# A change to a kernel

A Trainium2 kernel in raw Bass. Each change is traced through the code before it is run; then its result is given, and at the end why.

## The inputs

From the reference program:

~~~python
kernel_name = 'mk_sandwich_d1_jaxref_r4_043234'
_drawn_inputs = setup_inputs
def setup_inputs(seed: int=0):
    np.random.seed(seed)
    _w = jnp.asarray
    def _L0_attn_setup():
        import jax, jax.numpy as jnp
        import numpy as np
        D_MODEL = 256
        N_HEADS = 32
        HEAD_DIM = D_MODEL // N_HEADS
        EPS = 1e-05
        key = jax.random.key(seed)
        ks = jax.random.split(key, 6)
        B, S = (2, 512)
        scale = 1.0 / np.sqrt(D_MODEL)
        return {'x': jax.random.normal(ks[0], (B, S, D_MODEL), dtype=jnp.float32), 'Wqkv_w': jax.random.normal(ks[1], (3 * D_MODEL, D_MODEL), dtype=jnp.float32) * scale, 'Wqkv_b': jax.random.normal(ks[2], (3 * D_MODEL,), dtype=jnp.float32) * 0.01, 'gn_w': jnp.ones((D_MODEL,), dtype=jnp.float32), 'gn_b': jnp.zeros((D_MODEL,), dtype=jnp.float32), 'out_w': jax.random.normal(ks[3], (D_MODEL, D_MODEL), dtype=jnp.float32) * scale, 'out_b': jax.random.normal(ks[4], (D_MODEL,), dtype=jnp.float32) * 0.01}
    _L0_attn_in = _L0_attn_setup()
    def _L0_ffn_setup():
        import jax, jax.numpy as jnp
        import numpy as np
        TOP_K = 2
        def _ffn(x, gw, uw, dw):
            return jax.nn.silu(x @ gw.T) * (x @ uw.T) @ dw.T
        key = jax.random.key(seed)
        ks = jax.random.split(key, 8)
        w = lambda k, shape: jax.random.normal(k, shape, jnp.float32) * 0.02
        return dict(x=jax.random.normal(ks[0], (4, 512, 256), jnp.float32), gate_w=w(ks[1], (8, 256)), expert_gate=w(ks[2], (8, 704, 256)), expert_up=w(ks[3], (8, 704, 256)), expert_down=w(ks[4], (8, 256, 704)), shared_gate=w(ks[5], (704, 256)), shared_up=w(ks[6], (704, 256)), shared_down=w(ks[7], (256, 704)))
    _L0_ffn_in = _L0_ffn_setup()
    _d = {'L0_attn_x': _L0_attn_in['x'], 'L0_attn_Wqkv_w': _L0_attn_in['Wqkv_w'], 'L0_attn_Wqkv_b': _L0_attn_in['Wqkv_b'], 'L0_attn_gn_w': _L0_attn_in['gn_w'], 'L0_attn_gn_b': _L0_attn_in['gn_b'], 'L0_attn_out_w': _L0_attn_in['out_w'], 'L0_attn_out_b': _L0_attn_in['out_b'], 'L0_ffn_gate_w': _L0_ffn_in['gate_w'], 'L0_ffn_expert_gate': _L0_ffn_in['expert_gate'], 'L0_ffn_expert_up': _L0_ffn_in['expert_up'], 'L0_ffn_expert_down': _L0_ffn_in['expert_down'], 'L0_ffn_shared_gate': _L0_ffn_in['shared_gate'], 'L0_ffn_shared_up': _L0_ffn_in['shared_up'], 'L0_ffn_shared_down': _L0_ffn_in['shared_down']}
    _x0 = _d['L0_attn_x']
    _d['L0_attn_x'] = jax.random.normal(jax.random.fold_in(jax.random.key(seed), 1), (8, 512, 256), dtype=_x0.dtype)
    del _x0
    return _d
def setup_inputs(seed=0):
    import zlib
    import numpy as np
    out = dict(_drawn_inputs(seed))
    spreads = {'L0_attn_gn_w': (1.0, 0.2), 'L0_attn_gn_b': (0.0, 0.1)}
    factors = {}
    for name, (base, spread) in spreads.items():
        noise = np.random.default_rng([zlib.crc32(name.encode()), seed]).standard_normal(out[name].shape)
        drawn = base * np.exp(spread * noise) if base else spread * noise
        out[name] = jnp.asarray(drawn.astype(out[name].dtype))
    for name, factor in factors.items():
        out[name] = (out[name] * factor).astype(out[name].dtype)
    return out
~~~

## The kernel

This version passes the check below. Parts that the changes do not touch are left out, as marked.

~~~python
from contextlib import ExitStack
import concourse.bass as bass
from concourse import mybir
F32 = mybir.dt.float32
F16 = mybir.dt.float16
I32 = mybir.dt.int32
BF16 = mybir.dt.bfloat16
ALU = mybir.AluOpType
ACT = mybir.ActivationFunctionType
AX = mybir.AxisListType
P = 128
B, S, D = 8, 512, 256
HD = 8
TOK = B * S
NT = S // P
KD = D // P
E = 8
F = 704
FC = 6
GU = 2 * F
GJ = GU // P
TW = 256
TT = TW // P
NTILE = 2 * TOK // TW + E - 1
NCOL = NTILE * TT
NTB = TOK // P
EPS = 1e-5
X_SCALE = 2.0 ** 11
SLOT_GU = 2 * KD * GU
SLOT_DN = FC * 2 * D
NSLOT = E + 1
ORDER = [("G", 0), ("ln1_stats",), ("H", 0), ("ctx",), ("G", 1), ("ctx_out",), ("channel_stats",), ("H", 1), ("G", 2), ("group_mean",), ("H", 2),
# ... lines 33 to 39 left out
FIRST_HALF = ("ln1_stats", "ln1_apply", "turn1", "turn1_out", "q", "q_out", "kv", "kv_out", "state", "state_out")
LAST_ORDER = [("G", 0), ("ctx",), ("H", 0), ("route_probs", 0), ("ctx_out",), ("G", 1), ("channel_stats",), ("H", 1), ("G", 2), ("group_mean",),
# ... lines 42 to 47 left out
TAIL = [("G", 0), ("G", 1), ("H", 0), ("H", 1), ("G", 2), ("D", 0), ("route_top1", 1), ("H", 2), ("route_top2", 1), ("D", 1), ("prep_max", 0),
# ... lines 49 to 55 left out
KV_USES = [10, 11, 12, 13]
NA = 3
USES_FIRST = [TURN1, TURN1 + 1, QU, QU + 1] + KV_USES + [STATE]
USES_SECOND = [CTX, CTX + 1, GMEAN, GVAR, OUT, OUT + 1, TURN2, TURN2 + 1, LOGIT]
TERMS = [(k, hw, hx) for k in range(KD) for hw, hx in ((0, 0), (0, 1), (1, 0))]
def uses(b):
    first = USES_FIRST if not isinstance(b, int) or b < B - 1 else []
    second = USES_SECOND if not isinstance(b, int) or b >= 0 else []
    return sorted(first + second)
def build(nc, x_in, gu_in, dn_in, wqkv_in, wout_in, cols_in, rows_in, out):
    xf = x_in.rearrange("b s d -> (b s) d")
    of = out.rearrange("b s d -> (b s) d")
    with ExitStack() as ctx:
        def sb(name, cols, dt=F32, parts=P):
            return ctx.enter_context(nc.sbuf_tensor(name, [parts, cols], dt))
        def sem(name):
            return ctx.enter_context(nc.semaphore(name))
        xn2_d = nc.dram_tensor("xn2_d", (TOK, D + E), F32, kind="Internal").ap()
        x2_d = nc.dram_tensor("x2_d", (TOK, D), F32, kind="Internal").ap()
        acc_d = nc.dram_tensor("acc_d", (TOK + P, D), F32, kind="Internal").ap()
        wgu = sb("wgu", NSLOT * SLOT_GU, F16)
# ... lines 77 to 119 left out
        pw = sb("pw", 8)
# ... lines 121 to 129 left out
        stg_gu, stg_dn = wgu[:, E * SLOT_GU:].bitcast(F32), wdn[:, E * SLOT_DN:].bitcast(F32)
        last_gu, last_dn = att[:, 0:KD * GU], att[:, KD * GU:KD * GU + FC * D]
        def rt(n):
            return attw[:, 256 * n:256 * n + 256]
        r_p, r_t, r_o1, r_o2, r_m, r_c, r_s, r_x = (rt(n) for n in range(8))
        PART = ((0, NTB - NT), (NTB - NT, NTB))
        def part_of(a, n, per=E):
            return a[:, PART[n][0] * per:PART[n][1] * per]
        OHB = 4
# ... lines 139 to 146 left out
        GB = 4
        NGRP = B // GB
        y_rows = wdn[:, 0:B * 2048].bitcast(F32).rearrange("p (n t d) -> p n t d", n=B, t=NT)
        x2_rows = wgu[:, 0:B * 2048].bitcast(F32).rearrange("p (n t d) -> p n t d", n=B, t=NT)
        def rows_of(arr, g, r):
            return arr[:, bass.ds(GB * g + r, 1)].rearrange("p n t d -> p (n t) d")
        ps = [ctx.enter_context(nc.psum_tensor(f"ps{i}", [P, 512], F32)) for i in range(8)]
# ... lines 154 to 188 left out
        ctxn_made = sem("ctxn_made")
        nmr_made = sem("nmr_made")
        o_scaled = sem("o_scaled")
        xhl_made = sem("xhl_made")
        hi_x_made = sem("hi_x_made")
        logits_made = sem("logits_made")
        mx_made = sem("mx_made")
        diag_half = sem("diag_half")
        diag_made = sem("diag_made")
        max_spread = sem("max_spread")
        max_read = sem("max_read")
        scale_made = sem("scale_made")
        prep_hi = sem("prep_hi")
        prep_lo = sem("prep_lo")
        gu_done = sem("gu_done")
        silu_made = sem("silu_made")
        h_made = sem("h_made")
        hi_made = sem("hi_made")
        lo_made = sem("lo_made")
        dn_done = sem("dn_done")
        y_made = sem("y_made")
        y_stored = sem("y_stored")
        rt_link = sem("rt_link")
        diff_made = sem("diff_made")
        exp_made = sem("exp_made")
# ... lines 214 to 242 left out
        out_stored = sem("out_stored")
        def wait(eng, s, value):
            if not (isinstance(value, int) and value <= 0):
                eng.wait_ge(s, value)
        def slot_gu(slot, h, k, j, n=1):
            return wgu[:, bass.ds(slot * SLOT_GU + ((h * KD + k) * GJ + j) * P, n * P)]
        def slot_dn(slot, c, h):
            return wdn[:, bass.ds(slot * SLOT_DN + (h * FC + c) * D, D)]
        def piece_of(slot, h, n):
            if n < KD:
                at = slot * SLOT_GU + (h * KD + n) * GU
                return wgu[:, at:at + GU]
            at = slot * SLOT_DN + (h * FC + (n - KD) * FC // 2) * D
            return wdn[:, at:at + FC // 2 * D]
        def staged(gu, dn, n):
            return gu[:, n * GU:(n + 1) * GU] if n < KD else dn[:, (n - KD) * FC // 2 * D:(n - KD + 1) * FC // 2 * D]
        def scale_of(slot, n, lo=0, hi=P):
            return sc[lo:hi, bass.ds(slot * 4 + n, 1)]
        def passed(eng):
            eng.sem_inc(wait_passed, 1)
        READ = {LOGIT: (logits_made, 1, 1), STATE: (state_made, 1, 1), GMEAN: (gmean_made, 1, 1), GVAR: (gvar_made, 1, 1)}
# ... lines 264 to 266 left out
        def y_bank(u, tt):
            return (y_ps, att_ps)[u][tt][:, 0:D]
        def att_bank(n):
            return att_ps[n % NA]
        def bank_ready(pe, b, n):
            here = [m for m in uses(b) if m < n and m % NA == n % NA]
            back = [m for m in uses(b - 1) if m % NA == n % NA] if b > 0 or not here and b >= 0 else []
            if not here and not back:
                return
            rnd, m = (b, here[-1]) if here else (b - 1, back[-1])
            s, per, count = READ[m]
            pe.wait_ge(s, (rnd + 1 if m in USES_FIRST else rnd) * per + count)
        def use_done(eng, b, n):
            before = 0 if isinstance(b, int) and b < 0 else len(USES_FIRST) + b * (len(USES_FIRST) + len(USES_SECOND))
            eng.wait_ge(att_done, before + uses(b).index(n) + 1)
        def steps(b):
            if isinstance(b, int) and b == B - 1:
                yield from LAST_ORDER
                return
            for step in ORDER:
                kind = step[0]
                if isinstance(b, int) and b < 0 and kind not in FIRST_HALF or isinstance(b, int) and b == 0 and kind in ("G", "D", "H"):
                    continue
                yield step
        def xg_ps(r):
            return ps[6 + r][:, :].rearrange("p (k s) -> p k s", k=KD)
        NG = 4
        block = ctx.enter_context(nc.Block())
        @block.sync
        def _(sp):
            def load_x(b):
                sp.dma_start(xn, xf[bass.ds(b * S, S), :].rearrange("(t p) d -> p t d", p=P)).then_inc(x_loaded, 16)
# ... lines 299 to 302 left out
            sp.dma_start(attw[:, 2048:2816], rows_in.rearrange("(o n) -> o n", o=1).to_broadcast([P, 3 * D])).then_inc(setup_loaded, 16)
            def load_stage(s, gu, dn):
                sp.dma_start(gu, gu_in[s]).then_inc(stage_loaded, 16)
                sp.dma_start(dn, dn_in[s]).then_inc(stage_loaded, 16)
            def stage_slot(s):
                sp.wait_ge(prep_lo, s * NG)
                load_stage(s, stg_gu, stg_dn)
            def batch(b):
                if not isinstance(b, int) or b > 0:
                    sp.wait_ge(xn2_stored, b * 16)
                    use_done(sp, b - 1, TURN2 + 1)
                sp.dma_start(xres, xf[bass.ds(b * S, S), :].rearrange("(t p) d -> p t d", p=P)).then_inc(xres_loaded, 16)
                sp.wait_ge(x2_made, b + 1)
                sp.dma_start(x2_d[bass.ds(b * S, S), :].rearrange("(t p) d -> p t d", p=P), xres).then_inc(x2_stored, 16)
                if not isinstance(b, int) or b > 0:
                    store_shared(2 * b - 2)
                sp.wait_ge(xn2_made, b + 1)
                sp.dma_start(xn2_d[bass.ds(b * S, S), 0:D].rearrange("(t p) d -> p t d", p=P), xres).then_inc(xn2_stored, 16)
                if not isinstance(b, int) or b < B - 1:
                    if not isinstance(b, int) or b < B - 2:
                        use_done(sp, b, STATE)
                        load_x(b + 2)
                    stage_slot(b + 1)
                if not isinstance(b, int) or b > 0:
                    store_shared(2 * b - 1)
            def store_shared(t):
                sp.wait_ge(y_made, (t + 3) * TT)
                sp.dma_start(acc_d[bass.ds(t * TW, TW), :].rearrange("(t p) d -> p t d", p=P),
                             ysb[:, :].rearrange("p (t d) -> p t d", t=TT)).then_inc(y_stored, 16)
# ... lines 332 to 341 left out
            sp.wait_ge(logits_made, B)
            sp.wait_ge(prep_lo, E * NG)
            load_stage(E, last_gu, last_dn)
            sp.wait_ge(comb_made, 2)
# ... lines 346 to 348 left out
            def load_rows(arr, src, loaded, flying):
                for n in range(B):
                    if n >= flying:
                        sp.wait_ge(loaded[(n - flying) % GB], 16 * ((n - flying) // GB + 1))
                    sp.dma_start(arr[:, n], src[n * S:(n + 1) * S, :].rearrange("(t p) d -> p t d", p=P)).then_inc(loaded[n % GB], 16)
# ... lines 354 to 363 left out
        def _(pool):
# ... lines 365 to 371 left out
            g.iota(iota_i, pattern=[[1, P]], base=0, channel_multiplier=0).then_inc(link_p, 1)
            pool.wait_ge(link_p, 7)
            g.affine_select(out=ident[:, :], in_=ident[:, :], compare_op=ALU.not_equal, fill=1.0, base=0,
                            pattern=[[-1, P]], channel_multiplier=1).then_inc(const_made, 1)
            g.affine_select(out=upper[:, :], in_=upper[:, :], compare_op=ALU.is_gt, fill=0.0, base=0,
                            pattern=[[1, P]], channel_multiplier=-1).then_inc(const_made, 1)
            m3 = mask[:, :].rearrange("p (h c) -> p h c", c=HD)
            g.affine_select(out=m3, in_=m3, compare_op=ALU.is_ge, fill=0.0, base=0,
                            pattern=[[-HD, P // HD], [0, HD]], channel_multiplier=1).then_inc(link_p, 1)
            pool.wait_ge(link_p, 8)
            g.affine_select(out=m3, in_=m3, compare_op=ALU.is_ge, fill=0.0, base=HD - 1,
                            pattern=[[HD, P // HD], [0, HD]], channel_multiplier=-1).then_inc(const_made, 1)
            g.tensor_copy(iota16[:, :], iota_i).then_inc(const_made, 1)
            g.iota(lohi_i[:, 0:NTB], pattern=[[P, NTB]], base=0, channel_multiplier=1).then_inc(link_p, 1)
            g.iota(posi[:, 0:E], pattern=[[-1, E]], base=E, channel_multiplier=0).then_inc(link_p, 1)
            pool.wait_ge(link_p, 10)
            g.tensor_copy(tokf[:, :], lohi_i[:, 0:NTB]).then_inc(const_made, 1)
            g.tensor_copy(rev[:, :], posi[:, 0:E]).then_inc(const_made, 1)
            def root(n, b, cols):
                pool.wait_ge(ve_made[n], b + 1)
                g.tensor_tensor(rstd[n][:, 0:cols], ve[n][:, 0:cols], mhalf[:, 0:cols], ALU.pow).then_inc(rstd_made[n], 1)
            def batch(b):
                for step in steps(b):
                    if step[0] == "ln1_stats":
                        root(LN1, b + 1, NT)
                    if step[0] == "ctx_norm":
                        root(GN, b, KD)
                    if step[0] == "lno_stats":
                        root(LNO, b, NT)
                    if step[0] == "x2":
                        root(LN2, b, NT)
            batch(-1)
            batch(0)
            for b in range(1, B):
                batch(b)
            for step in TAIL:
                if step[0] == "one_hots":
                    pool.wait_ge(remainders_made, 1)
                    for h in range(1, OHB):
                        j = OHB * step[1] + h
                        wait(pool, onehot_used, j - OHB + 1)
                        for m in range(2):
                            n = m * NTB + j
                            ins = g.tensor_scalar(oh_lo[:, h, m, :], iota16[:, :], lof[:, n:n + 1], None, ALU.is_equal)
                        ins.then_inc(onehot_lo_made, 1)
            pool.wait_ge(idx_made, 2)
            pool.wait_ge(xn2_stored, B * 16)
            pool.wait_ge(comb_stored, 16)
            def gather_x(i, r, first):
                if not first:
                    pool.wait_ge(xg_turned, i - 1)
                    pool.wait_ge(yw_made, i - 1)
                    pool.wait_ge(xg_loaded[r], 16 * (i - r))
                g.tensor_copy(idxc[:, 2 * r:2 * r + 2], idx[:, bass.ds(i * TT, TT)]).then_inc(idxc_made, 1)
                pool.wait_ge(idxc_made, i + 1)
                passed(pool)
                for t in range(TT):
                    g.indirect_dma_start(xg[:, r, t, :], None, xn2_d[:, :],
                                         bass.IndirectOffsetOnAxis(ap=idxc[:, 2 * r + t:2 * r + t + 1], axis=0)).then_inc(xg_loaded[r], 16)
            def scatter(i, r, ahead=True):
                pool.wait_ge(y_made, (2 * B + i + 3) * TT)
                g.tensor_copy(idxc[:, 4:6], idx_s[:, bass.ds(i * TT, TT)]).then_inc(idxs_made, 1)
                pool.wait_ge(idxs_made, i + 1)
                passed(pool)
                for t in range(TT):
                    g.indirect_dma_start(acc_d, bass.IndirectOffsetOnAxis(ap=idxc[:, 4 + t:5 + t], axis=0), ysb[:, t * D:(t + 1) * D], None,
                                         compute_op=ALU.add).then_inc(scattered, 16)
                    if t == 0 and ahead:
                        gather_x(i + 3, r, False)
                    pool.wait_ge(scattered, 16 * (TT * i + t + 1))
                    passed(pool)
                pool.sem_inc(y_added, 1)
            gather_x(0, 0, True)
            gather_x(1, 1, True)
            pool.wait_ge(y_stored, 16 * (2 * B + 1))
            pool.wait_ge(spare_rows, 16)
            gather_x(2, 0, False)
            with pool.Fori(0, (NTILE - 3) // 2) as pair:
# ... lines 450 to 453 left out
            with pool.Fori(0, NGRP) as k:
                for r in range(GB):
                    pool.wait_ge(x2_loaded[r], 16 * (k + 1))
                    pool.wait_ge(cmb_norm, NT * (GB * k + r + 1))
                    passed(pool)
                    g.tensor_tensor(rows_of(x2_rows, k, r), rows_of(x2_rows, k, r), rows_of(y_rows, k, r), ALU.add).then_inc(out_made, 1)
        @block.scalar
        def _(act):
# ... lines 462 to 467 left out
            for lo, hi in ((0, D), (D, 3 * D)):
                a.activation(wqkvT[:, 0, :, lo:hi], early[:, :, lo:hi], ACT.Copy, scale=colv[:, 6:7]).then_inc(w_hi_made, 1)
            act.wait_ge(setup_loaded, 48)
            def gate_up(t, c, slot):
                q = t * FC + c
                act.wait_ge(gu_done, q + 1)
                passed(act)
                if c < FC - 1:
                    a.activation(silu[:, c % 2 * TW:(c % 2 + 1) * TW], gu_ps[c % 2][:, 0:TW], ACT.Silu,
                                 scale=scale_of(slot, 0)).then_inc(silu_made, 1)
                else:
                    a.activation(silu[64:P, TW:2 * TW], gu_ps[1][0:64, 0:TW], ACT.Silu,
                                 scale=scale_of(slot, 0, 0, 64)).then_inc(silu_made, 1)
            def hidden_hi(t, c):
                q = t * FC + c
                act.wait_ge(h_made, q + 3)
                act.wait_ge(dn_done, q + 1)
                h = hf[:, c % 2 * TW:(c % 2 + 1) * TW]
                o = hT[:, c * 2 * TW:c * 2 * TW + TW]
                if c < FC - 1:
                    a.copy(o, h).then_inc(hi_made, 1)
                else:
                    a.copy(o[0:64], h[64:P])
                    a.copy(o[64:P], h[64:P]).then_inc(hi_made, 1)
            def y_out(t, u, slot, routed=None):
                act.wait_ge(dn_done, FC + (t + 1) * FC)
                if routed is None:
                    act.wait_ge(y_stored, 16 * (t + 1))
                else:
                    act.wait_ge(y_added, routed + 1)
                    act.wait_ge(yw_made, routed + 1)
                passed(act)
                for tt in range(TT):
                    by = scale_of(slot, 2) if routed is None else yw[:, TT * u + tt:TT * u + tt + 1]
                    ins = a.activation(ysb[:, tt * D:(tt + 1) * D], y_bank(u, tt), ACT.Copy, scale=by)
                    ins.then_inc(y_made, 1)
            def ffn_step(kind, n, t0, slot):
                t, c = t0 + n // FC, n % FC
                if kind == "H":
                    gate_up(t, c, slot)
                    if n > 0:
                        hidden_hi(t0 + (n - 1) // FC, (n - 1) % FC)
                    if n == 2 * FC - 1:
                        hidden_hi(t, c)
                elif kind == "D" and c == FC - 1:
                    y_out(t, 0, slot)
            def prep(s, n, gu, dn):
                act.wait_ge(scale_made, s + 1)
                wait(act, prep_lo, s * NG)
                a.activation(piece_of(s, 0, n), staged(gu, dn, n), ACT.Copy, scale=pw[:, 4 + n // KD:5 + n // KD]).then_inc(prep_hi, 1)
            def route_probs(n):
                act.wait_ge(diff_made, n + 1)
                a.activation(part_of(r_p, n), part_of(r_t, n), ACT.Exp).then_inc(exp_made, 1)
            def batch(b):
                for step in steps(b):
                    kind = step[0]
                    if kind in "GDH":
                        ffn_step(kind, step[1], 2 * b - 2, 0)
                    if kind == "route_probs":
                        route_probs(step[1])
                    if kind == "turn1_out":
                        for k in range(KD):
                            use_done(act, b, TURN1 + k)
                            a.activation(xq[:, 0, k, :], att_bank(TURN1 + k)[:, :], ACT.Copy, scale=X_SCALE).then_inc(xq_hi, 1)
                    if kind == "q_out":
                        for m in range(KD):
                            use_done(act, b, QU + m)
                            a.activation(qT[:, m, :], att_bank(QU + m)[:, :], ACT.Identity, bias=colv[:, m:m + 1],
                                         scale=colv[:, 7:8]).then_inc(q_made, 1)
                    if kind == "ctx_out":
                        for m in range(KD):
                            use_done(act, b, CTX + m)
                            a.copy(qT[:, m, :], att_bank(CTX + m)[:, :]).then_inc(ctx_made, 1)
                    if kind == "prep":
                        prep(b, step[1], stg_gu, stg_dn)
                    if kind == "lno_apply":
                        act.wait_ge(nmr_made, b + 1)
                        for t in range(NT):
                            a.activation(orow[:, t, :], orow[:, t, :], ACT.Identity, bias=nmr[:, t:t + 1], scale=rstd[LNO][:, t:t + 1]).then_inc(o_scaled, 1)
                    if kind == "turn2_out":
                        use_done(act, b, TURN2)
                        a.copy(xT[:, 0, :], att_bank(TURN2)[:, :]).then_inc(xT2a_made, 1)
                    if kind == "xhl":
                        act.wait_ge(xT2a_made, b + 1)
                        act.wait_ge(xT2b_made, b + 1)
                        for k in range(KD):
                            if k == 0:
                                wait(act, gu_done, 2 * FC * b)
                            a.activation(xhl_v[:, 0, k, :], xT[:, k, :], ACT.Copy, scale=X_SCALE).then_inc(hi_x_made, 1)
                    if kind == "logits_out":
                        use_done(act, b, LOGIT)
                        a.copy(logits[:, bass.ds(b * NT * E, NT * E)], att_bank(LOGIT)[:, 0:NT * E]).then_inc(logits_made, 1)
            batch(-1)
            batch(0)
# ... lines 562 to 569 left out
            def turned_x(i, r):
                act.wait_ge(xg_turned, i + 1)
                a.activation(xt16[:, r, 0], xg_ps(r), ACT.Copy, scale=X_SCALE).then_inc(xt_hi, 1)
            def routed(i, r, slot, before, turn=True):
                t = 2 * B + i
# ... lines 575 to 606 left out
            def deviation(g, r):
                act.wait_ge(cmb_ve, GB * g + r + 1)
                a.activation(cmb_dev[r], ve[r][:, :], ACT.Sqrt).then_inc(cmb_sd, 1)
            def scaling(g, r):
                act.wait_ge(cmb_nmr, GB * g + r + 1)
                passed(act)
                rows = rows_of(y_rows, g, r)
                for t in range(NT):
                    a.activation(rows[:, t, :], rows[:, t, :], ACT.Identity, bias=cmb_shift[r][:, t:t + 1],
                                 scale=rstd[r][:, t:t + 1]).then_inc(cmb_norm, 1)
            with act.Fori(0, NGRP) as g:
                for r in range(GB):
# ... lines 619 to 621 left out
        def _(pe):
# ... lines 623 to 625 left out
            def gate_up(t, c, slot, x, x_sem, x_count):
                q = t * FC + c
                if c == 0:
                    pe.wait_ge(x_sem, x_count)
                pe.wait_ge(h_made, q + 1)
                halves = ((c, 0), (5 + c, TW)) if c < FC - 1 else ((GJ - 1, 0),)
                for j, at in halves:
                    o = gu_ps[c % 2][:, at:at + TW]
                    for n, (k, hw, hx) in enumerate(TERMS):
                        ins = te.matmul(o, slot_gu(slot, hw, k, j), x(hx, k), start=(n == 0), stop=(n == len(TERMS) - 1))
                ins.then_inc(gu_done, 1)
            def down(t, u, c, slot, tiles_out=2):
                q = t * FC + c
                if c == 0:
                    pe.wait_ge(y_made, (t + tiles_out) * TT)
                pe.wait_ge(lo_made, q + 3)
                for tt in range(TT):
                    def h(hl):
                        at = (c * 2 + hl) * TW + tt * P
                        return hT[:, at:at + P]
                    pairs = ((0, 0), (0, 1), (1, 0)) if c < FC - 1 else ((0, 0), (0, 1))
                    for n, (hh, hw) in enumerate(pairs):
                        ins = te.matmul(y_bank(u, tt), h(hh), slot_dn(slot, c, hw), start=(c == 0 and n == 0),
                                        stop=(c == FC - 1 and n == 1))
                ins.then_inc(dn_done, 1)
            def ffn_step(kind, n, t0, b):
                t, c = t0 + n // FC, n % FC
                if kind == "G":
                    u = n // FC
                    gate_up(t, c, 0, lambda h, k: xhl_v[:, h, k, u * TW:(u + 1) * TW], xhl_made, b * KD)
                elif kind == "D":
                    down(t, 0, c, 0)
            def spread(s):
                pe.wait_ge(diag_made, s + 2)
                wait(pe, max_read, s + 1)
                te.matmul(max_ps[:, 0:2 * P], ones16[:, :], diag[:, :], start=True, stop=True).then_inc(max_spread, 1)
            def turn(b, n, rows, made, count):
                pe.wait_ge(made, count)
                for k in range(KD):
                    bank_ready(pe, b, n + k)
                    for t in range(NT):
                        ins = te.transpose(att_bank(n + k)[:, t * P:(t + 1) * P], rows[:, t, k * P:(k + 1) * P], ident[:, :])
                    ins.then_inc(att_done, 1)
# ... lines 669 to 741 left out
            for step in TAIL:
# ... lines 743 to 752 left out
                if kind == "invert":
                    for h in range(OHB):
                        j = OHB * step[1] + h
                        pe.wait_ge(onehot_made, j + 1)
                        wait(pe, onehot_lo_made, (OHB - 1) * step[1] + h)
                        for m in range(2):
                            ins = te.matmul(att_ps[1][:, 0:80], oh_lo[:, h, m, :], oh_hi[:, h, m, :], start=(j == 0 and m == 0), stop=(j == NTB - 1 and m == 1))
                        ins.then_inc(onehot_used, 1)
            pe.wait_ge(eid_made, 1)
            def turn_x(i, r, first):
                pe.wait_ge(xg_loaded[r], 16 * (i + 2 - r))
                if not first:
                    pe.wait_ge(xt_lo, i - 1)
                for k in range(KD):
                    for t in range(TT):
                        ins = te.transpose(xg_ps(r)[:, k, t * P:(t + 1) * P], xg[:, r, t, k * P:(k + 1) * P], ident[:, :])
                ins.then_inc(xg_turned, 1)
            def routed(i, r, slot, before, turn=True, later=None):
                t = 2 * B + i
                def gu(c):
                    gate_up(t, c, slot, lambda h, k: xt16[:, r, h, k, :], xt_lo, i + 1)
# ... lines 774 to 792 left out
            def expert_of(i):
                return pe.value_load(eid[0:1, bass.ds(i, 1)], min_val=1, max_val=E)
# ... lines 795 to 815 left out
        def _(dve):
# ... lines 817 to 819 left out
            def weight_scale():
# ... lines 821 to 828 left out
                dve.wait_ge(max_read, 1)
                v.tensor_scalar(pw[:, 0:1], mxa[:, 0:1], 2.0 ** -30, None, ALU.max).then_inc(setup_link, 1)
                dve.wait_ge(setup_link, 2)
                v.tensor_scalar(pw[:, 2:3].bitcast(I32), pw[:, 0:1].bitcast(I32), 0x7F800000, None, ALU.bitwise_and).then_inc(setup_link, 1)
                dve.wait_ge(setup_link, 3)
                v.reciprocal(pw[:, 0:1], pw[:, 2:3]).then_inc(setup_link, 1)
                dve.wait_ge(setup_link, 4)
                v.tensor_scalar(colv[:, 6:7], pw[:, 0:1], 2.0 ** 14, None, ALU.mult)
                v.tensor_scalar(colv[:, 7:8], pw[:, 2:3], 2.0 ** -14 / X_SCALE, None, ALU.mult).then_inc(wscale_made, 1)
                dve.wait_ge(wscale_made, 1)
            def weight_lo():
                for n, (lo, hi) in enumerate(((0, D), (D, 3 * D))):
                    dve.wait_ge(w_hi_made, n + 1)
                    v.scalar_tensor_tensor(out=wqkvT[:, 1, :, lo:hi], in0=early[:, :, lo:hi], scalar=colv[:, 6:7], in1=wqkvT[:, 0, :, lo:hi],
                                           op0=ALU.mult, op1=ALU.subtract).then_inc(w_lo_made, 1)
                dve.wait_ge(setup_loaded, 48)
                dve.wait_ge(const_made, 6)
            L_FIRST, L_SECOND, L_PREP = 2, 9, 4
            links = [0]
            def linked(ins, base):
                ins.then_inc(link_v, 1)
                links[0] += 1
                dve.wait_ge(link_v, base + links[0])
            def link_base(b):
                return 0 if isinstance(b, int) and b < 0 else L_FIRST + b * (L_FIRST + L_SECOND + L_PREP)
            def stats(src, b, n, base):
                for t in range(NT):
                    ins = v.bn_stats(st6[n][:, 6 * t:6 * t + 6], src[:, t, :])
                linked(ins, base)
                for t in range(NT):
                    ins = v.bn_aggr(mv[n][:, 2 * t:2 * t + 2], st6[n][:, 6 * t:6 * t + 6])
                linked(ins, base)
                v.tensor_scalar(ve[n][:, :], mv[n].rearrange("p (t s) -> p t s", s=2)[:, :, 1], EPS, None, ALU.add).then_inc(ve_made[n], 1)
            def normalise(rows, n):
                for t in range(NT):
                    ins = v.tensor_scalar(rows[:, t, :], rows[:, t, :], mv[n][:, 2 * t:2 * t + 1], rstd[n][:, t:t + 1], ALU.subtract, ALU.mult)
                return ins
            def gate_up(t, c, slot):
                q = t * FC + c
                dve.wait_ge(silu_made, q + 1)
                dve.wait_ge(lo_made, q + 1)
                lo = 0 if c < FC - 1 else 64
                up = gu_ps[c % 2][:, TW:2 * TW] if c < FC - 1 else gu_ps[1][64:P, 0:TW]
                v.scalar_tensor_tensor(out=hf[lo:P, c % 2 * TW:(c % 2 + 1) * TW], in0=up, scalar=scale_of(slot, 1, lo, P),
                                       in1=silu[lo:P, c % 2 * TW:(c % 2 + 1) * TW], op0=ALU.mult, op1=ALU.mult).then_inc(h_made, 1)
            def hidden_lo(t, c):
                q = t * FC + c
                dve.wait_ge(hi_made, q + 1)
                h = hf[:, c % 2 * TW:(c % 2 + 1) * TW]
                hi = hT[:, c * 2 * TW:c * 2 * TW + TW]
                if c < FC - 1:
                    lo = hT[:, c * 2 * TW + TW:(c + 1) * 2 * TW]
                    v.tensor_tensor(lo, h, hi, ALU.subtract).then_inc(lo_made, 1)
                else:
                    v.tensor_tensor(hi[64:P], h[64:P], hi[64:P], ALU.subtract).then_inc(lo_made, 1)
            def ffn_step(kind, n, t0, slot):
                if kind == "H":
                    gate_up(t0 + n // FC, n % FC, slot)
                    if n > 0:
                        hidden_lo(t0 + (n - 1) // FC, (n - 1) % FC)
                    if n == 2 * FC - 1:
                        hidden_lo(t0 + n // FC, n % FC)
            def prep_max(s, n, gu, dn):
                dve.wait_ge(stage_loaded, 32 * (s + 1))
                part = staged(gu, dn, n) if n < KD else dn
                v.tensor_reduce(mx[:, n:n + 1], part, AX.X, ALU.max, apply_absolute_value=True).then_inc(mx_made, 1)
            def prep_diag(s):
                dve.wait_ge(mx_made, 3 * s + 3)
                dve.wait_ge(max_spread, s + 1)
                v.tensor_scalar(diag[:, 0:P], ident[:, :], mx[:, 0:1], None, ALU.mult).then_inc(diag_half, 1)
                v.tensor_scalar(diag[:, P:2 * P], ident[:, :], mx[:, 2:3], None, ALU.mult)
                dve.wait_ge(diag_half, s + 1)
                v.scalar_tensor_tensor(out=diag[:, 0:P], in0=ident[:, :], scalar=mx[:, 1:2], in1=diag[:, 0:P], op0=ALU.mult, op1=ALU.max).then_inc(diag_made, 1)
            def prep_scale(s, base):
                dve.wait_ge(max_spread, s + 2)
                wait(dve, prep_lo, s * NG)
                def l2(ins):
                    linked(ins, base)
                v.tensor_reduce(mxa[:, 0:2], max_ps[:, 0:2 * P].rearrange("p (a n) -> p a n", a=2), AX.X, ALU.max).then_inc(max_read, 1)
                dve.wait_ge(max_read, s + 2)
                l2(v.tensor_scalar(pw[:, 0:2], mxa[:, 0:2], 2.0 ** -30, None, ALU.max))
                l2(v.tensor_scalar(pw[:, 2:4].bitcast(I32), pw[:, 0:2].bitcast(I32), 0x7F800000, None, ALU.bitwise_and))
                l2(v.reciprocal(pw[:, 0:2], pw[:, 2:4]))
                v.tensor_scalar(pw[:, 4:6], pw[:, 0:2], 2.0 ** 14, None, ALU.mult)
                v.tensor_scalar(scale_of(s, 0), pw[:, 2:3], 2.0 ** -14 / X_SCALE, None, ALU.mult)
                v.tensor_scalar(scale_of(s, 1), pw[:, 0:1], 2.0 ** -17 / X_SCALE, None, ALU.mult)
                l2(v.scalar_tensor_tensor(out=pw[:, 6:7], in0=pw[:, 2:3], scalar=pw[:, 2:3], in1=pw[:, 3:4], op0=ALU.mult, op1=ALU.mult))
                v.tensor_scalar(scale_of(s, 2), pw[:, 6:7], 2.0 ** -11, None, ALU.mult).then_inc(scale_made, 1)
            def prep(s, n, gu, dn):
                dve.wait_ge(prep_hi, s * NG + n + 1)
                v.scalar_tensor_tensor(out=piece_of(s, 1, n), in0=staged(gu, dn, n), scalar=pw[:, 4 + n // KD:5 + n // KD], in1=piece_of(s, 0, n),
                                       op0=ALU.mult, op1=ALU.subtract).then_inc(prep_lo, 1)
            rlinks = [0]
            def rl(ins):
                ins.then_inc(rt_link, 1)
                rlinks[0] += 1
                dve.wait_ge(rt_link, rlinks[0])
            def te8(a):
                return a.rearrange("p (t e) -> p t e", e=E)
            def by_tile(a):
                return a.rearrange("p (t o) -> p t o", o=1).to_broadcast([P, a.shape[-1], E])
            ends, tiles, tiles_i, base_, n255 = (small[:, 128 + 8 * n:136 + 8 * n] for n in range(5))
            one8 = small[:, 168:176]
            def route(kind, n):
                count = PART[n][1] - PART[n][0]
                lg, pr, df, o1, o2, mm, cc, xx = (part_of(arr, n) for arr in (logits[:, :], r_p, r_t, r_o1, r_o2, r_m, r_c, r_x))
                m1, m2, mr, ms = (part_of(small[:, NTB * m:NTB * (m + 1)], n, 1) for m in range(4))
                w1, w2 = (part_of(wts[:, NTB * m:NTB * (m + 1)], n, 1) for m in range(2))
                rev_b = rev[:, :].rearrange("p (o e) -> p o e", o=1).to_broadcast([P, count, E])
                def first_of(dst, top):
                    rl(v.tensor_reduce(top, te8(pr), AX.X, ALU.max))
                    rl(v.tensor_tensor(te8(xx), te8(pr), by_tile(top), ALU.is_equal))
                    rl(v.tensor_tensor(te8(xx), te8(xx), rev_b, ALU.mult))
                    rl(v.tensor_reduce(mr, te8(xx), AX.X, ALU.max))
                    rl(v.tensor_tensor(te8(dst), rev_b, by_tile(mr), ALU.is_equal))
                if kind == "route_probs":
                    dve.wait_ge(logits_made, B - 1 + n)
                    rl(v.tensor_reduce(ms, te8(lg), AX.X, ALU.max))
                    v.tensor_tensor(te8(df), te8(lg), by_tile(ms), ALU.subtract).then_inc(diff_made, 1)
                if kind == "route_top1":
                    dve.wait_ge(exp_made, n + 1)
                    rl(v.tensor_reduce(ms, te8(pr), AX.X, ALU.add))
                    rl(v.reciprocal(mr, ms))
                    rl(v.tensor_tensor(te8(pr), te8(pr), by_tile(mr), ALU.mult))
                    first_of(o1, m1)
                if kind == "route_top2":
                    rl(v.scalar_tensor_tensor(out=pr, in0=o1, scalar=-2.0, in1=pr, op0=ALU.mult, op1=ALU.add))
                    first_of(o2, m2)
                    v.tensor_tensor(mm, o1, o2, ALU.add).then_inc(m_made, 1)
                    rl(v.tensor_tensor(ms, m1, m2, ALU.add))
                    rl(v.tensor_scalar(ms, ms, 1e-20, None, ALU.add))
                    rl(v.reciprocal(mr, ms))
                    v.tensor_tensor(w1, m1, mr, ALU.mult)
                    rl(v.tensor_tensor(w2, m2, mr, ALU.mult))
                    v.tensor_tensor(te8(df), te8(o1), by_tile(w1), ALU.mult)
                    rl(v.tensor_tensor(te8(cc), te8(o2), by_tile(w2), ALU.mult))
                    v.tensor_tensor(df, df, cc, ALU.add).then_inc(comb_made, 1)
                    if n == 0:
                        v.tensor_scalar(tokf[:, 0:NTB // 2], tokf[:, 0:NTB // 2], -float(TOK // 2), None, ALU.add)
                        v.tensor_scalar(tokf[:, NTB // 2:], tokf[:, NTB // 2:], 1.0 - TOK // 2, None, ALU.add)
                        rl(v.memset(one8, 1.0))
            def batch(b):
# ... lines 971 to 973 left out
                for step in steps(b):
# ... lines 975 to 987 left out
                    if kind == "turn1_out":
                        for k in range(KD):
                            dve.wait_ge(xq_hi, KD * (b + 1) + k + 1)
                            v.scalar_tensor_tensor(out=xq[:, 1, k, :], in0=att_bank(TURN1 + k)[:, :], scalar=X_SCALE, in1=xq[:, 0, k, :],
                                                   op0=ALU.mult, op1=ALU.subtract).then_inc(xq_lo, 1)
                    if kind == "kv_out":
                        t = step[1]
# ... lines 995 to 998 left out
                        use_done(dve, b, STATE)
                        for m in range(KD):
                            ins = v.tensor_tensor(state[:, m * P:(m + 1) * P], att_bank(STATE)[:, m * P:(m + 1) * P], mask[:, :], ALU.mult)
                        ins.then_inc(state_made, 1)
                    if kind.startswith("route"):
                        route(kind, step[1])
                    if kind == "prep_max":
                        prep_max(b, step[1], stg_gu, stg_dn)
                    if kind == "prep_diag":
                        prep_diag(b)
                    if kind == "prep_scale":
                        prep_scale(b, base)
                    if kind == "prep":
                        prep(b, step[1], stg_gu, stg_dn)
                    if kind == "channel_stats":
                        dve.wait_ge(ctx_made, KD * (b + 1))
                        for m in range(KD):
                            ins = v.bn_stats(st6[GN][:, 6 * m:6 * m + 6], qT[:, m, :])
                        linked(ins, base)
                        for m in range(KD):
                            ins = v.bn_aggr(gst[:, 2 * m:2 * m + 2], st6[GN][:, 6 * m:6 * m + 6])
                        ins.then_inc(gstat_made, 1)
                    if kind == "group_mean":
                        use_done(dve, b, GMEAN)
                        v.tensor_scalar(gst[:, 4:8], att_bank(GMEAN)[:, 0:4], 1.0 / HD, None, ALU.mult).then_inc(gmean_made, 1)
                        dve.wait_ge(gmean_made, b + 1)
# ... lines 1025 to 1065 left out
                    if kind == "xhl":
                        dve.wait_ge(xT2b_made, b + 1)
                        for k in range(KD):
                            dve.wait_ge(hi_x_made, KD * b + k + 1)
                            v.scalar_tensor_tensor(out=xhl_v[:, 1, k, :], in0=xT[:, k, :], scalar=X_SCALE, in1=xhl_v[:, 0, k, :],
                                                   op0=ALU.mult, op1=ALU.subtract).then_inc(xhl_made, 1)
                return links[0]
            assert batch(-1) == L_FIRST
# ... lines 1074 to 1077 left out
            links[0] = 0
            tail_base = link_base(B - 1) + L_SECOND + L_PREP
            for step in TAIL:
                kind = step[0]
                if kind in "GDH":
                    ffn_step(kind, step[1], 2 * B - 2, 0)
                if kind == "prep_max":
                    prep_max(B, step[1], last_gu, last_dn)
                if kind == "prep_diag":
                    prep_diag(B)
                if kind == "prep_scale":
                    prep_scale(B, tail_base)
                if kind == "prep":
                    prep(B, step[1], last_gu, last_dn)
                if kind in ("route_top1", "route_top2"):
                    route(kind, step[1])
                if kind == "route_slots":
                    dve.wait_ge(counted, 1)
                    dve.wait_ge(comb_made, 2)
                    rl(v.tensor_copy(r_c, att_ps[0][:, 256:512]))
                    for e in range(E):
                        ins = v.tensor_tensor_scan(te8(r_s)[:, :, e], ones[:, 0:NTB], te8(r_c)[:, :, e], 0.0, ALU.mult, ALU.add)
                    rl(ins)
                    rl(v.tensor_tensor(r_x, r_s, r_c, ALU.subtract))
                    rl(v.tensor_tensor(r_x, r_x, att_ps[0][:, 0:256], ALU.add))
                    rl(v.tensor_scalar(n255.bitcast(I32), te8(r_s)[:, NTB - 1, :], float(TW - 1), None, ALU.add))
# ... lines 1104 to 1125 left out
                if kind == "one_hots":
                    for h in range(OHB):
                        j = OHB * step[1] + h
                        wait(dve, onehot_used, j - OHB + 1)
                        for m in range(2):
                            n = m * NTB + j
# ... lines 1132 to 1146 left out
            def turned_x(i, r):
                dve.wait_ge(xt_hi, i + 1)
                v.scalar_tensor_tensor(out=xt16[:, r, 1].rearrange("p k s -> p (k s)"), in0=ps[6 + r][:, :], scalar=X_SCALE,
                                       in1=xt16[:, r, 0].rearrange("p k s -> p (k s)"), op0=ALU.mult, op1=ALU.subtract).then_inc(xt_lo, 1)
            def routed(i, r, slot, before, turn=True):
                t = 2 * B + i
                def gu(c):
                    gate_up(t, c, slot)
                gu(0)
# ... lines 1156 to 1186 left out
            def group_stats(g, r):
                dve.wait_ge(acc_loaded[r], 16 * (g + 1))
                passed(dve)
                rows = rows_of(y_rows, g, r)
                for t in range(NT):
                    ins = v.bn_stats(st6[r][:, 6 * t:6 * t + 6], rows[:, t, :])
                ins.then_inc(cmb_stats, 1)
            def group_variance(g, r):
                n = GB * g + r
                dve.wait_ge(cmb_stats, n + 1)
                passed(dve)
                for t in range(NT):
                    ins = v.bn_aggr(mv[r][:, 2 * t:2 * t + 2], st6[r][:, 6 * t:6 * t + 6])
                ins.then_inc(cmb_mean, 1)
                dve.wait_ge(cmb_mean, n + 1)
                v.tensor_scalar(ve[r][:, :], mv[r].rearrange("p (t s) -> p t s", s=2)[:, :, 1], EPS, None, ALU.add).then_inc(cmb_ve, 1)
            def group_shift(g, r):
                n = GB * g + r
                dve.wait_ge(cmb_sd, n + 1)
                v.reciprocal(rstd[r][:, :], cmb_dev[r]).then_inc(cmb_rstd, 1)
                dve.wait_ge(cmb_rstd, n + 1)
                v.scalar_tensor_tensor(out=cmb_shift[r], in0=mv[r].rearrange("p (t s) -> p t s", s=2)[:, :, 0], scalar=-1.0, in1=rstd[r][:, :],
                                       op0=ALU.mult, op1=ALU.mult).then_inc(cmb_nmr, 1)
# ... lines 1210 to 1216 left out
    def f32(name):
        return _np.asarray(inputs[name])
    def gate_up(g, u):
        g, u = (w.T.reshape(KD, P, F) for w in (g, u))
        n5 = 5 * P
        w = _np.concatenate([g[:, :, :n5], u[:, :, :n5], g[:, :, n5:], u[:, :, n5:]], axis=2)
        return w.transpose(1, 0, 2).reshape(P, KD * GU)
    def down(d):
        w = d.T
        w = _np.concatenate([w, w[5 * P:]], axis=0)
        return w.reshape(FC, P, D).transpose(1, 0, 2).reshape(P, FC * D)
    def by_partition(w):
        return w.T.reshape(KD, P, -1).transpose(1, 0, 2).reshape(P, -1)
    eg, eu, ed = f32("L0_ffn_expert_gate"), f32("L0_ffn_expert_up"), f32("L0_ffn_expert_down")
    gu = [gate_up(f32("L0_ffn_shared_gate"), f32("L0_ffn_shared_up"))] + [gate_up(eg[e], eu[e]) for e in range(E)]
    dn = [down(f32("L0_ffn_shared_down"))] + [down(ed[e]) for e in range(E)]
# ... lines 1233 to 1243 left out
def kernel(**inputs):
# ... lines 1245 to 1249 left out
    for name, a in _laid_out(inputs).items():
        a = _np.ascontiguousarray(a)
        arrays[f"in_{name}"] = a
        args.append(nc.dram_tensor(f"in_{name}", a.shape, mybir.dt.from_np(a.dtype), kind="ExternalInput").ap())
    args.append(nc.dram_tensor("out_x", (B, S, D), F32, kind="ExternalOutput").ap())
# ... lines 1255 to 1258 left out
~~~

## The check

Each version is built for the chip and then run in the instruction-level simulator with its race detector on. The run must end, and the outputs must be finite and agree with the reference within bounds. A version can fail by a data race, a semaphore race, a deadlock, NaN or inf, wrong values, a read of memory that it has not written, or a refusal by the build. The simulator fills memory that was never written with NaN and refuses most reads of bytes that still belong to an earlier tile. The race detector takes semaphore waits and drains, with what follows from them, as order. Queue order serves between TensorE's matmuls and transposes, except in the row-tile case below; on another engine it does not order a compute instruction's write after an earlier compute instruction's read, whatever the distance. It also counts as data races, when nothing orders them, two engines on one PSUM bank and 32-partition quadrant, reads included; two matmuls from different row tiles of one tiling mode into one bank and quadrant; and two Pool instructions in which different Q7 cores both read or both write the same 16 partitions, the cores being counted from each operand's start partition. A wait on an engine's compute instruction covers its earlier compute instructions. Most reads of SBUF or PSUM bytes last written under another tensor's name are refused, padding included.

## Change 1, to the kernel above

~~~diff
--- before.py
+++ after.py
@@ -198,6 +198,7 @@
         max_spread = sem("max_spread")
         max_read = sem("max_read")
         scale_made = sem("scale_made")
+        prep_scaled = sem("prep_scaled")
         prep_hi = sem("prep_hi")
         prep_lo = sem("prep_lo")
         gu_done = sem("gu_done")
@@ -387,6 +388,16 @@
             pool.wait_ge(link_p, 10)
             g.tensor_copy(tokf[:, :], lohi_i[:, 0:NTB]).then_inc(const_made, 1)
             g.tensor_copy(rev[:, :], posi[:, 0:E]).then_inc(const_made, 1)
+            def prep_low(s, n, gu, dn):
+                pool.wait_ge(prep_hi, s * NG + n + 1)
+                g.tensor_tensor(piece_of(s, 1, n), staged(gu, dn, n), piece_of(s, 0, n), ALU.subtract).then_inc(prep_lo, 1)
+            def prep(s, n, gu, dn):
+                pool.wait_ge(scale_made, s + 1)
+                g.tensor_scalar(staged(gu, dn, n), staged(gu, dn, n), pw[:, 4 + n // KD:5 + n // KD], None, ALU.mult).then_inc(prep_scaled, 1)
+                if n > 0:
+                    prep_low(s, n - 1, gu, dn)
+                if n == NG - 1:
+                    prep_low(s, n, gu, dn)
             def root(n, b, cols):
                 pool.wait_ge(ve_made[n], b + 1)
                 g.tensor_tensor(rstd[n][:, 0:cols], ve[n][:, 0:cols], mhalf[:, 0:cols], ALU.pow).then_inc(rstd_made[n], 1)
@@ -394,6 +405,8 @@
                 for step in steps(b):
                     if step[0] == "ln1_stats":
                         root(LN1, b + 1, NT)
+                    if step[0] == "prep":
+                        prep(b, step[1], stg_gu, stg_dn)
                     if step[0] == "ctx_norm":
                         root(GN, b, KD)
                     if step[0] == "lno_stats":
@@ -405,6 +418,8 @@
             for b in range(1, B):
                 batch(b)
             for step in TAIL:
+                if step[0] == "prep":
+                    prep(B, step[1], last_gu, last_dn)
                 if step[0] == "one_hots":
                     pool.wait_ge(remainders_made, 1)
                     for h in range(1, OHB):
@@ -512,9 +527,8 @@
                 elif kind == "D" and c == FC - 1:
                     y_out(t, 0, slot)
             def prep(s, n, gu, dn):
-                act.wait_ge(scale_made, s + 1)
-                wait(act, prep_lo, s * NG)
-                a.activation(piece_of(s, 0, n), staged(gu, dn, n), ACT.Copy, scale=pw[:, 4 + n // KD:5 + n // KD]).then_inc(prep_hi, 1)
+                act.wait_ge(prep_scaled, s * NG + n + 1)
+                a.copy(piece_of(s, 0, n), staged(gu, dn, n)).then_inc(prep_hi, 1)
             def route_probs(n):
                 act.wait_ge(diff_made, n + 1)
                 a.activation(part_of(r_p, n), part_of(r_t, n), ACT.Exp).then_inc(exp_made, 1)
@@ -652,6 +666,8 @@
                 t, c = t0 + n // FC, n % FC
                 if kind == "G":
                     u = n // FC
+                    if n == 0 and b == 1:
+                        pe.wait_ge(prep_lo, NG)
                     gate_up(t, c, 0, lambda h, k: xhl_v[:, h, k, u * TW:(u + 1) * TW], xhl_made, b * KD)
                 elif kind == "D":
                     down(t, 0, c, 0)
@@ -914,10 +930,6 @@
                 v.tensor_scalar(scale_of(s, 1), pw[:, 0:1], 2.0 ** -17 / X_SCALE, None, ALU.mult)
                 l2(v.scalar_tensor_tensor(out=pw[:, 6:7], in0=pw[:, 2:3], scalar=pw[:, 2:3], in1=pw[:, 3:4], op0=ALU.mult, op1=ALU.mult))
                 v.tensor_scalar(scale_of(s, 2), pw[:, 6:7], 2.0 ** -11, None, ALU.mult).then_inc(scale_made, 1)
-            def prep(s, n, gu, dn):
-                dve.wait_ge(prep_hi, s * NG + n + 1)
-                v.scalar_tensor_tensor(out=piece_of(s, 1, n), in0=staged(gu, dn, n), scalar=pw[:, 4 + n // KD:5 + n // KD], in1=piece_of(s, 0, n),
-                                       op0=ALU.mult, op1=ALU.subtract).then_inc(prep_lo, 1)
             rlinks = [0]
             def rl(ins):
                 ins.then_inc(rt_link, 1)
@@ -1008,8 +1020,6 @@
                         prep_diag(b)
                     if kind == "prep_scale":
                         prep_scale(b, base)
-                    if kind == "prep":
-                        prep(b, step[1], stg_gu, stg_dn)
                     if kind == "channel_stats":
                         dve.wait_ge(ctx_made, KD * (b + 1))
                         for m in range(KD):
@@ -1087,8 +1097,6 @@
                     prep_diag(B)
                 if kind == "prep_scale":
                     prep_scale(B, tail_base)
-                if kind == "prep":
-                    prep(B, step[1], last_gu, last_dn)
                 if kind in ("route_top1", "route_top2"):
                     route(kind, step[1])
                 if kind == "route_slots":
~~~

### Trace

1. The diff by hunk.
 - New semaphore `prep_scaled`.
 - Pool gains `prep_low` (subtract into `piece_of(s,1,n)`, increments `prep_lo`) and `prep` (in-place scaling of `staged(...)`, increments `prep_scaled`).
 - Pool `batch` calls `prep` at "prep" steps with `stg_gu, stg_dn`; Pool's TAIL loop calls it with `last_gu, last_dn`.
 - ScalarE `prep` waits `prep_scaled` instead of `scale_made` and `prep_lo`, and becomes a plain copy.
 - TensorE waits `prep_lo >= NG` before the first gate_up of batch 1.
 - VectorE loses `prep` and its two calls, so it loses `wait_ge(prep_hi, ...)`.

2. Counts. NG = 4; n runs 0..3. For s=0: `prep_scaled` reaches 1,2,3,4; ScalarE waits 0*4+n+1. Pool at n=0 scales only; n=1 scales and then lows 0; n=3 scales, lows 2, lows 3. `prep_lo` ends at 4 per s, as in the old code, so `stage_slot` waiting `s*NG` and `load_stage(E)` waiting `E*NG` still count right. In the last trip s=8, `prep_scaled` ends at 36 and `prep_lo` at 36.

3. Does Pool reach every "prep" step? `steps(b)` skips G, D, H at b=0 and non-FIRST_HALF steps at b=-1; "prep" is not in FIRST_HALF, so s starts at 0. At b=B-1 it comes from LAST_ORDER, and s=8 from TAIL. The order lists are partly hidden, but all engines walk the same ones, so the counts agree.

4. Operand legality. The staging views are F32 bitcasts of slot E in `wgu` and `wdn`. For TAIL, `last_gu` and `last_dn` are slices of `att`, whose dtype is unseen, loaded as F32. Output `piece_of` is F16 in SBUF. Pool touches no PSUM. The scale is `pw[:, 4..5]`, a [P,1] F32 operand. Widths: n=0,1 give GU=1408; n=2,3 give 3*256=768, equal on both sides.

5. Arithmetic. The old hi was f16(w*scale), and lo was w*scale - hi. Now w' = w*scale is stored as fp32, hi = f16(w'), lo = w' - hi. The scale is a power of two because of the mask 0x7F800000, so w' is exact and the results match.

6. Is the in-place scaling ordered after the staged load and the maximum reading it? `scale_made >= s+1` comes from VectorE at the end of `prep_scale`; `prep_max` waited `stage_loaded`, and its reads finish before `diag_made`, `max_spread` and `prep_scale`. For n=2,3 the region of `dn` is read by `prep_max` n=2, also covered. The load is therefore behind it.

7. Does the hi/lo write overlap the staging? For s=8, slot E itself is written while staging is `att`: `piece_of(8, ...)` overwrites stg bytes. Old readers in `prep` were ScalarE and VectorE of s=7; now they are Pool (its scaling and `prep_low`, s=7) and ScalarE. ScalarE's write at s=8 waits `prep_scaled >= 33`, which is a Pool instruction issued after Pool's `prep_low` for s=7. It also follows `scale_made >= 9`, and `prep_scale(8)` waits `prep_lo >= 32`, so Pool's earlier reads are complete through that wait. Pool's own lo write follows the same wait.

8. Pool in-order hazards. At n, Pool scales n and then lows n-1, which waits `prep_hi >= s*4+n`. ScalarE increments that after its copy, which waited `prep_scaled`. `prep_low` reads the staged bytes that Pool's own scale wrote: the chain Pool scale, `prep_scaled`, ScalarE copy, `prep_hi`, Pool wait orders it, across cores also. For n=3's final `prep_low`, `prep_hi >= 4` does the same.

9. Two Pool instructions without a wait: scale of n beside low of n-1, and low n beside the next root. Both use all 128 partitions from partition 0, so each Q7 core keeps its own 16 partitions, and the pieces are disjoint.

10. Reuse of `pw`. Pool now reads `pw[:, 4:6]`; VectorE rewrites it in `prep_scale(s+1)`, which waits `prep_lo >= (s+1)*NG`, after every Pool scaling of s. The ScalarE read is gone. Setup's `weight_scale` writes only `pw[:,0:1]` and `pw[:,2:3]` on printed lines.

11. Restaging. `stage_slot(s)` loads over the staging after `prep_lo >= s*NG`. The last Pool low and ScalarE's copy of s-1 precede it. Good for the in-place write too.

12. What went with VectorE's removed `prep`? Its waits on `prep_hi` implied order from ScalarE to VectorE, and a wait on a later VectorE compute instruction covered the slots' lo pieces. Consumers of weights on TensorE: for slot 0, `gate_up` waits `xhl_made` and `h_made`. Formerly VectorE's `xhl_made` of batch 0 followed prep on VectorE, covering lo and, through `prep_hi`, hi. Now the added `prep_lo >= 4` at b==1, n==0 covers it. Is n==0 of kind G reached with b==1? G is skipped at b=0, and ORDER starts with ("G", 0), so yes for a Python-int b. Pool's loop runs `for b in range(1, B)`, suggesting ints; TensorE's own loop is hidden. If it were a Fori there, the Python test `b == 1` could not serve as the guard. Several helper branches test `isinstance(b, int)`, yet `LAST_ORDER` is chosen only for ints, and Pool's visible loop is static. The down weights of slot 0 come later on the same queue and are covered too.

13. Routed experts, slots 1..8. TensorE's first routed gate_up waits `xt_lo` and `h_made`, and `pe.wait_ge(eid_made, 1)`. Slots 1..7: `prep_scale(8)` on VectorE waits `prep_lo >= 32`, and later VectorE work carries it. Slot 8's lo pieces were followed by VectorE `xt_lo` increments; now Pool writes them. Do they precede the first routed use? Pool's TAIL loop precedes `gather_x(0,...)`, and TensorE's `turn_x` waits `xg_loaded`. In `gather_x`, `idxc` copy increments `idxc_made` and Pool waits `idxc_made >= 1`, a wait covering its earlier instructions, including `prep_low(8,3)`. Gather then DMA then `xg_loaded` then transpose then `gu`. This closes slot 8 for TensorE; hi closes through `prep_hi`.

14. Later reuse of those regions: the `y_rows`/`x2_rows` loads over `wdn`/`wgu` come after the routed loop, hence after step 13's chain. What `att` is used for between is hidden: if it holds `xg` or `xt16`, the gather writes of `xg`, and the writes of `xt16` after `xg_turned`, follow the same Pool wait. VectorE writes to `att` views during the TAIL after its own former prep would lose the order; the one-hots `oh_lo` and `oh_hi` are such candidates with hidden addresses.

15. `load_stage(E, last_gu, last_dn)` waits `logits_made >= B` and `prep_lo >= 32`. Does anything else depend on VectorE having seen it? Pool's read follows `scale_made`.

16. Deadlock. In the TAIL, Pool's prep waits for `scale_made` (VectorE) and `prep_hi` (ScalarE); ScalarE's `prep(n)` waits only Pool's scale n, already issued. Within batches, does Pool's wait for `scale_made` at a prep step stall a `root` VectorE needs earlier? Steps follow one order: VectorE issues `prep_scale` before the prep step, and what it needs earlier precedes it in Pool's order. `prep_low(s,0)` at step n=1 needs ScalarE to reach prep n=0, an earlier step. At n=3 it needs ScalarE at the same step; ScalarE's earlier steps depend on Pool only through earlier Pool instructions. VectorE `prep_scale(s+1)` waits `prep_lo >= (s+1)*4`, met in the previous batch. No cycle on printed lines.

17. TAIL `one_hots` on Pool: waits `remainders_made` by VectorE, whose TAIL has no prep. Pool's prep steps need `prep_scale(8)`, which precedes them in TAIL for VectorE as well. If one_hots lies before prep, the order is common to all engines.

18. Weighing. The riskiest new accesses are Pool's lo writes read by TensorE: slot 0 closes by `pe.wait_ge(prep_lo, NG)`, slot 8 by `pool.wait_ge(idxc_made, i + 1)` ahead of the gather. What stays open is hidden aliasing of `att` with TAIL buffers. No printed line gives a failure, so a pass is expected.

Verdict before the run: it passes the check (chance of passing: 70 in 100).

### Result

The version passed the check. It also gave the right result on a Trainium2 chip.

## Why change 1 passed

A near version failed with a data race:

~~~text
RaceCondition: Single-core race (core 0)
READ(wgu) without proper synchronization with prior op WRITE(wgu) which is Pool instruction #31, but this READ is only synchronized with Pool instructions through #30.
Prior Instruction I-285 :  PL TensorTensor wait:S[prep_hi]>=2 out=[dt.float16@wgu_set+4224:[[50688, 128], [1, 1408]]] in=[dt.float32@wgu_set+23936:[[25344, 128], [1, 1408]], dt.float16@wgu_set+1408:[[50688, 128], [1, 1408]]] op=AluOpType.subtract  update:S[prep_lo]++1
[cut]
~~~

From that version to this one:

~~~diff
--- before.py
+++ after.py
@@ -667,4 +667,6 @@
                 if kind == "G":
                     u = n // FC
+                    if n == 0 and b == 1:
+                        pe.wait_ge(prep_lo, NG)
                     gate_up(t, c, 0, lambda h, k: xhl_v[:, h, k, u * TW:(u + 1) * TW], xhl_made, b * KD)
                 elif kind == "D":
~~~

The most exposed place is slot 0's low pieces: Pool now writes them, TensorE reads them. The guard is `pe.wait_ge(prep_lo, NG)` at `n == 0 and b == 1`. G is skipped at b=0, so this precedes the first slot-0 matmul. Only four low subtractions bring `prep_lo` to 4; the last waits `prep_hi >= 4`, so the high pieces are covered too.

The near version differs by those two lines alone. Its message names the write `I-285`: output offset 4224 is (1*2+1)*1408, the low half of slot 0's piece n=1, made by `prep_low(0, 1, ...)`. Pool issues it directly after scaling n=2, so #30 is likely that scaling. TensorE was ordered through #30, likely by way of ScalarE's copy of n=2, but not through #31. The cut message does not name the reader; likely a `gate_up` matmul of batch 1.

The rule comes from the check: semaphore waits, with what follows from them, order engines. `gate_up` waits `xhl_made` and `h_made`, neither of which Pool increments. In the kernel before the change, VectorE wrote the low pieces, each at its own step, and TensorE likely got its order from a later VectorE increment. The step order is left out.

The trace in hindsight. The forecast was right. Step 12 decided it: it named the added wait, and step 18 named the new writer of the low pieces. One sentence of step 12 goes too far. Its "Formerly VectorE's `xhl_made` of batch 0 followed prep on VectorE" rests on the left-out order. The near message shows that it does not hold for piece n=3: had ScalarE copied n=3 before its `xhl`, `prep_scaled >= 4` would have covered #31, and VectorE walked the same steps. Piece n=3 holds down weights, so the first `gate_up` did not need it.

Step 12's worry about TensorE's hidden loop is settled, since the pass and the near failure show that the guard fires. The pass finds no race from step 14's hidden `att` aliasing in the simulator. Steps 3, 16 and 17 also lean on left-out order lists, and step 17 on a hidden increment of `remainders_made`.

To carry over. When a write moves to another engine and is deferred by one step, check that each first reader is ordered after the new writer's increment for what it reads, by its own wait or through a chain of waits, since semaphores of the old writer may no longer cover it.
